# A change to a kernel

A Trainium2 kernel in raw Bass. Each change is traced through the code before it is run; then its result is given, and at the end why.

## The inputs

From the reference program:

~~~python
kernel_name = 'mk_perceiver_d1_seqx_r2_4f2c6f'
~~~

The reference program's inputs, by name, type and shape:

~~~text
x: float32 [8, 128, 512]
ctx_768: float32 [8, 2048, 384]
mask_BxS2_bk0: bool [8, 2048]
L0_xattn_W_q: float32 [512, 512]
L0_xattn_W_k: float32 [384, 512]
L0_xattn_W_v: float32 [384, 512]
L0_xattn_W_o: float32 [512, 512]
L0_xattn_b_o: float32 [512]
L0_attn_Wq: float32 [512, 1024]
L0_attn_Wkv: float32 [512, 2048]
L0_attn_Wo: float32 [1024, 512]
L0_ffn_w_gate: float32 [2048, 512]
L0_ffn_w_up: float32 [2048, 512]
L0_ffn_w_down: float32 [512, 2048]
~~~

## The kernel

This version passes the check below. Parts that the changes do not touch are left out, as marked.

~~~python
from contextlib import ExitStack
import concourse.bass as bass
from concourse import mybir
ALU = mybir.AluOpType
ACT = mybir.ActivationFunctionType
F32 = mybir.dt.float32
F32R = mybir.dt.float32r
BF16 = mybir.dt.bfloat16
I32 = mybir.dt.int32
U8 = mybir.dt.uint8
AX_X = mybir.AxisListType.X
P = 128
# ... lines 13 to 17 left out
START = 3
def kernel_body(nc, x, ctx_768, mask, xa_wq, xa_wk, xa_wv, xa_wo, xa_bo,
                                at_wq, at_wkv, at_wo, w_gate, w_up, w_down, out):
    B, N, D = x.shape
    S, CD = ctx_768.shape[1:]
    DK, CK = D // P, CD // P
    H, DH = xa_wq.shape[1] // 64, 64
    HD2 = at_wq.shape[1]
    PAIRS = HD2 // P
    OK = HD2 // P
# ... lines 28 to 32 left out
    G = N // 16
    PIECE = 1024
    SCALE = 1.0 / 8.0
    assert (N, D, B, H, DH, G, PAIRS) == (P, 512, 8, 8, 64, 8, 8)
    x_mid_dram = nc.dram_tensor("x_mid_dram", [B, N, D], F32, kind="Internal").ap()
    code_dram = nc.dram_tensor("code_dram", [1, B], I32, kind="Internal").ap()
    tern_dram = nc.dram_tensor("tern_dram", [G, P, 3 * PIECE], BF16, kind="Internal").ap()
    with ExitStack() as ctx:
        def sb(name, shape, dt=F32):
            return ctx.enter_context(nc.sbuf_tensor(name, shape, dt))
        ident = sb("ident", [P, P])
        ident_b = sb("ident_b", [P, P], BF16)
# ... lines 45 to 88 left out
        def at(name, kib, *dims, dt=F32):
            return nc.alloc_sbuf_tensor_at(name, [P, *dims], dt, offset=BASE + 1024 * kib)
        class Split:
            def __init__(self, name, kib, *dims):
                size = 4
                for d in dims:
                    size *= d
                self.hi = at(name + "_hi", kib, *dims, dt=F32R)
                self.lo = at(name + "_lo", kib + size // 1024, *dims, dt=F32R)
        x_all = at("x_all", 0, B, D)
# ... lines 99 to 103 left out
        kT = Split("kT", 100, DK, CHUNK)
        qT = Split("qT", 116, DK, P)
        onT = Split("onT", 120, DK, P)
        cx = at("cx", 124, CT, CD)
        v_sb = at("v_sb", 130, CT, D)
        probs = at("probs", 138, H, CHUNK)
        pT = at("pT", 154, 2, CHUNK)
        xo = at("xo", 158, D)
        xn_c = at("xn_c", 160, D)
        on_c = at("on_c", 162, D)
        o_all = at("o_all", 164, B, D)
        qT_all = at("qT_all", 180, DK, B * P)
        bo = at("bo", 196, D)
        wq = Split("wq", 164, DK, D)
        xnT_a = Split("xnT_a", 100, 2, D)
        xn_a = at("xn_a", 88, 2, D)
        q_a = at("q_a", 92, 2, D)
        wq_raw = at("wq_raw", 138, DK, D)
        wk_raw = at("wk_raw", 146, CK, D)
        wv_raw = at("wv_raw", 130, CK, D)
        wo_raw = at("wo_raw", 108, DK, D)
        mask_all = at("mask_all", 158, S, dt=U8)
        wv2_raw = at("wv2_raw", 180, DK, HD2)
        wv2 = Split("wv2", 88, DK, HD2)
        lnT_g = Split("lnT_g", 48, 2, D)
        absw = [at("absw0", 56, 3, PIECE), at("absw1", 68, 3, PIECE)]
        v_all = at("v_all", 124, G, HD2)
        wo2 = Split("wo2", 48, OK, D)
        wo2_raw = at("wo2_raw", 0, D)
        tern = at("tern", 2, 3 * PIECE, dt=BF16)
        o_T = at("o_T", 88, PAIRS, G * P)
# ... lines 135 to 138 left out
        p2 = [[p2_even[:, 0, :], p2_even[:, 1, :]], [p2_odd0[:], p2_odd1[:]]]
        pT2 = at("pT2", 168, 2, 512)
        wqk_raw = at("wqk_raw", 8, 2 * DK, P)
        wqk_even = Split("wqk_even", 80, 2 * DK, P)
        wqk_odd_hi = at("wqk_odd_hi", 12, 2 * DK, P, dt=F32R)
        wqk_odd_lo = at("wqk_odd_lo", 120, 2 * DK, P, dt=F32R)
        wqk_hi_of = [wqk_even.hi, wqk_odd_hi]
        wqk_lo_of = [wqk_even.lo, wqk_odd_lo]
# ... lines 147 to 160 stand in the diff
        bank_b = [b[:, :].bitcast(BF16) for b in bank]
        key_bank = [bank[0], bank[1], bank[2], bank[0]]
        value_bank = [bank[2], bank[0], bank[1], bank[2]]
        started = {}
        def sems(engine, names):
            made = [ctx.enter_context(nc.semaphore(n)) for n in names.split()]
            if engine:
# ... lines 168 to 176 stand in the diff
            "pe", "xnT_ps q_ps qT_ps cxT_ps kT_ps s_ps v_ps pT_ps pv_ps onT_ps lnT_ps xo_ps v2_ps mean_ps qk_ps "
            "s2_ps pT2_ps o2_ps y2_ps wT_ps xqT_ps g_ps u_ps hqT_ps y_ps")
        (wq_hi, wk_hi, wo_hi, xnT_hi, q_done, qT_hi, cxT_hi, kT_hi, v_done, p_done, alpha_done, pT_act, onT_hi, lnT_hi, xo_done,
         wv2_hi, lnTg_done, v2_act, wqk_hi, qT2_done, p2_done, pT2_act, tern_rounded, wo2_hi, oT_hi, wT_act,
         xq_done, xqT_done, sg_done, h_round, hq_done, hqT_done, y_scaled) = sems(
            "act", "wq_hi wk_hi wo_hi xnT_hi q_done qT_hi cxT_hi kT_hi v_done p_done alpha_done pT_act onT_hi lnT_hi xo_done "
            "wv2_hi lnTg_done v2_act wqk_hi qT2_done p2_done pT2_act tern_rounded wo2_hi oT_hi wT_act "
            "xq_done xqT_done sg_done h_round hq_done hqT_done y_scaled")
        (code_made, code_packed, flag_step, ln_step, var_a, xn_a_done, wq_lo, xnT_lo, qTall_done, unseen_done,
         qT_lo, bias_done, cxT_lo, kT_lo, cmax_done, negm_done, shift_done, update_step, l_done, pT_dve, o_done,
         rinv_done, on_done, onT_lo, lnT_lo, ln_step_c, var_c, xn_c_done, wv2_lo, absw_done, v2_dve, asum_done, mean_step,
         wscale_done, wqk_lo, kT2_done, amax2_done, nmax2_done, pT2_dve, rsum2_done, o2_done, tern_clipped, tern_done,
         wo2_lo, oT_lo, x2_done, wT_dve, ln_step_f, var_f, xr_done, h_done, habs_step, hscale_done, h_clip) = sems(
# ... lines 190 to 192 left out
            "wscale_done wqk_lo kT2_done amax2_done nmax2_done pT2_dve rsum2_done o2_done tern_clipped tern_done "
            "wo2_lo oT_lo x2_done wT_dve ln_step_f var_f xr_done h_done habs_step hscale_done h_clip")
        (rstd_a, wv_hi, w_lo, zeroed, biased, x_mid, rstd_c, pn_done, rstd_f, scales_done, down_scaled, y_done) = sems(
            "pool", "rstd_a wv_hi w_lo zeroed biased x_mid rstd_c pn_done rstd_f scales_done down_scaled y_done")
# ... lines 197 to 215 left out
        UNITS = 2 * PAIRS
        def of_groups(t, j, half):
            return t[:, j, 4 * half:4 * half + 4]
# ... lines 219 to 231 left out
        def tile_of(t, n):
            return t[:, bass.ds(within(n), 1), :].rearrange("p a d -> p (a d)")
# ... lines 234 to 239 left out
        def _(sp):
# ... lines 241 to 253 left out
            turned, read = sp.alloc_register("sp_turned"), sp.alloc_register("sp_read")
            sp.reg_mov(turned, START)
            sp.reg_mov(read, START)
            def load_chunk(first_key):
# ... lines 258 to 265 left out
                sp.dma_start(mask_row[:], mask_v[:, bass.ds(first_key, CHUNK)]).then_inc(mrow_in, 16)
# ... lines 267 to 275 left out
            sp.dma_start(wv2_raw[:], wkv_v[:, :, HD2:2 * HD2]).then_inc(wv2_in, 16)
            with sp.Fori(0, B) as b:
                sp.wait_ge(x_mid, START + b + 1)
                sp.dma_start(x_mid_dram[bass.ds(b, 1)].rearrange("a p d -> p (a d)"), tile_of(x_all, b)).then_inc(x_mid_out, 16)
            sp.wait_ge(lnT_lo, START + B)
            sp.wait_ge(x_mid_out, 16 * B)
            for g in range(G):
                if g >= 2:
                    sp.wait_ge(absw_done, START + g - 1)
                to = absw[g % 2]
                sp.dma_start(to[:, 0, :].rearrange("p (t i) -> p t i", t=2), gate_v[g]).then_inc(absw_in[g % 2], 16)
                sp.dma_start(to[:, 1, :].rearrange("p (t i) -> p t i", t=2), up_v[g]).then_inc(absw_in[g % 2], 16)
                sp.dma_start(to[:, 2, :].rearrange("p (t i) -> p t i", t=DK), down_v[g]).then_inc(absw_in[g % 2], 16)
                if g == 0:
                    sp.dma_start(wqk_raw[:, 0:DK, :], wq2_v[:, :, 0:P]).then_inc(wqk_in, 16)
                    sp.dma_start(wqk_raw[:, DK:2 * DK, :], wkv_v[:, :, 0:P]).then_inc(wqk_in, 16)
            def load_weights(piece, slot):
                to, piece = tern_raw[:, bass.ds(slot, 1), :].rearrange("p a n -> p (a n)"), bass.ds(piece, 1)
                for w, (view, t) in enumerate(((gate_v, 2), (up_v, 2), (down_v, DK))):
                    sp.dma_start(to[:, w * PIECE:(w + 1) * PIECE].rearrange("p (t i) -> p t i", t=t),
                                 view[piece].rearrange("a p t i -> p (a t) i")).then_inc(traw_in, 16)
            def pair_weights(column):
                sp.dma_start(wqk_raw[:, 0:DK, :], wq2_v[:, :, bass.ds(column, P)]).then_inc(wqk_in, 16)
                sp.dma_start(wqk_raw[:, DK:2 * DK, :], wkv_v[:, :, bass.ds(column, P)]).then_inc(wqk_in, 16)
            sp.wait_ge(wv2_lo, START + DK)
            load_weights(0, 0)
            sp.dma_start(wo2_raw[:], at_wo[0:P, :]).then_inc(wo2_in, 16)
            sp.wait_ge(traw_in, 48)
# ... lines 304 to 306 left out
            with sp.Fori(1, PAIRS - 1) as m:
                row, column, made = sp.snap(m * P), sp.snap(m * P + P), sp.snap(m - 1)
                ahead, slot, pieces_in = sp.snap(m + 1), sp.snap((m + 1) & 1), sp.snap(48 * (m + 1))
                sp.wait_ge(wqk_lo, START + m + 1)
                pair_weights(column)
                sp.wait_ge(wo2_lo, START + m)
                sp.dma_start(wo2_raw[:], at_wo[bass.ds(row, P), :]).then_inc(wo2_in, 16)
                sp.wait_ge(traw_in, pieces_in)
                sp.wait_ge(tern_done, START + m)
                sp.dma_start(tern_dram[bass.ds(made, 1)].rearrange("a p n -> p (a n)"), tern[:]).then_inc(tern_out, 16)
                load_weights(ahead, slot)
            sp.wait_ge(wo2_lo, START + PAIRS - 1)
# ... lines 319 to 342 stand in the diff
                sp.wait_ge(y_done, START + g + 1)
                sp.dma_start(out[:, bass.ds(first, 16), :],
                             x_all[:, bass.ds(tile, 1), :].rearrange("p a d -> p (a d)")).then_inc(y_out, 16)
            sp.wait_ge(y_out, 16 * G)
        @block.gpsimd
        def _(pool):
            start(pool, "pool")
            nc.gpsimd.memset(ident[:], 0.0).then_inc(const_step, 1)
            nc.gpsimd.memset(ident_b[:], 0.0).then_inc(const_step, 1)
            nc.gpsimd.memset(onehot[:], 0.0).then_inc(const_step, 1)
            nc.gpsimd.memset(block_mask[:], 0.0).then_inc(const_step, 1)
            nc.gpsimd.memset(ones[:], 1.0).then_inc(consts, 1)
            nc.gpsimd.memset(ones_b[:], 1.0).then_inc(consts, 1)
            nc.gpsimd.memset(neg_half[:], -0.5).then_inc(const_step, 1)
            for c in range(NC):
                nc.gpsimd.memset(weight4[:, c:c + 1], float(1 << c)).then_inc(consts, 1)
            for b in range(B):
                nc.gpsimd.memset(weight16[:, b:b + 1], float(2 ** (NC * (b % 4)))).then_inc(const_step, 1)
            pool.wait_ge(const_step, 5 + B)
            nc.gpsimd.memset(block_mask[0:16, :], -BIG).then_inc(const_step, 1)
            for m in (ident, ident_b):
                nc.gpsimd.affine_select(out=m[:], in_=m[:], compare_op=ALU.not_equal, fill=1.0, base=0,
                                        pattern=[[-1, P]], channel_multiplier=1).then_inc(consts, 1)
            v = onehot[0:16, :].rearrange("k (a q) -> k a q", q=16)
            nc.gpsimd.affine_select(out=v, in_=v, compare_op=ALU.not_equal, fill=1.0, base=0,
                                    pattern=[[0, P // 16], [-1, 16]], channel_multiplier=1).then_inc(consts, 1)
            pool.wait_ge(const_step, 6 + B)
            v = block_mask[0:16, :].rearrange("k (a q) -> k a q", q=16)
            nc.gpsimd.affine_select(out=v, in_=v, compare_op=ALU.not_equal, fill=0.0, base=0,
                                    pattern=[[0, CHUNK // 16], [-1, 16]], channel_multiplier=1).then_inc(consts, 1)
            def rsqrt(b, var, done):
                pool.wait_ge(var, START + b + 1)
                nc.gpsimd.tensor_tensor(rstd[:, bass.ds(within(b), 1)], var_eps[:, bass.ds(within(b), 1)], neg_half[:, 0:1], ALU.pow).then_inc(done, 1)
            def residual(b):
                pool.wait_ge(xo_done, START + b + 1)
                nc.gpsimd.tensor_tensor(settled_p[:], ones[:, 0:1], ones[:, 0:1], ALU.mult)
                nc.gpsimd.tensor_tensor(tile_of(x_all, b), tile_of(x_all, b), xo[:], ALU.add).then_inc(x_mid, 1)
# ... lines 380 to 382 left out
            def weights_low(raw, to):
                nc.gpsimd.tensor_tensor(to.lo[:], raw[:], f32(to.hi[:]), ALU.subtract).then_inc(w_lo, 1)
# ... lines 385 to 399 left out
            for b in range(B):
                nc.gpsimd.tensor_tensor(x_all[:, b, :], x_all[:, b, :], bo[:], ALU.add).then_inc(biased, 1)
# ... lines 402 to 448 left out
        def _(pe):
            start(pe, "pe")
            mm, tr = nc.tensor.matmul, nc.tensor.transpose
            def product(to, left, right, nk, waits=None):
                n = 0
                for a, b in (("hi", "hi"), ("lo", "hi"), ("hi", "lo")):
                    for k in range(nk):
                        if waits:
                            waits(a, b, k)
                        last = mm(to, left(k, a), right(k, b), start=(n == 0), stop=(n == 3 * nk - 1))
                        n += 1
                return last
            def part(split, which):
                return split.hi if which == "hi" else split.lo
            pe.wait_ge(consts, 10)
            def turn_x1(t, u):
                pe.wait_ge(xn_a_done, START + 2 * t + u + 1)
                pe.wait_ge(xnT_lo, START + 2 * t + u - 1)
                for k in range(DK):
                    last = tr(bank[u][:, k * P:(k + 1) * P], xn_a[:, u, k * P:(k + 1) * P], ident[:])
# ... lines 469 to 482 left out
            def turn_queries(t, u):
                pe.wait_ge(q_done, START + 2 * t + u + 1)
                pe.wait_ge(qTall_done, START + 2 * t + u - 1)
                for k in range(DK):
                    last = tr(bank[4 + u][:, k * P:(k + 1) * P], q_a[:, u, k * P:(k + 1) * P], ident[:])
# ... lines 488 to 506 left out
            def turn_context(n):
                pe.wait_ge(cx_in, 16 * n + 16)
                for i in range(CK):
                    pe.wait_ge(v_done, START + CT * n - CK + i + 1)
                    for t in range(CT):
                        last = tr(bank[i][:, t * P:(t + 1) * P], cx[:, t, i * P:(i + 1) * P], ident[:])
# ... lines 513 to 530 left out
            def chunk(b, n):
                ahead = pe.snap(n + 1)
                def scores(h):
# ... lines 534 to 541 left out
                    to = bank[3 + h % 2][:]
                    mm(to, ones_b[:], bias_row[:], start=True, stop=False)
                    for a, c in (("hi", "hi"), ("hi", "lo"), ("lo", "hi")):
                        last = mm(to, part(qT, a)[o:o + DH, h // 2, :], part(kT, c)[o:o + DH, h // 2, :],
                                  start=False, stop=(a == "lo"))
                    last.then_inc(s_ps, 1)
                def turn(h):
# ... lines 549 to 554 left out
                    for t in range(CT):
                        last = tr(bank[5 + h % 2][:, t * P:(t + 1) * P], probs[:, h, t * P:(t + 1) * P], ident[:])
                    last.then_inc(pT_ps, 1)
                def attend(h):
# ... lines 559 to 563 left out
                    for t in range(CT):
                        last = mm(bank[7][:, h * DH:(h + 1) * DH], pT[:, h % 2, t * P:(t + 1) * P],
# ... lines 566 to 590 left out
            def turn_output(b):
                pe.wait_ge(on_done, START + b + 1)
                for k in range(DK):
                    last = tr(bank[5][:, k * P:(k + 1) * P], on_c[:, k * P:(k + 1) * P], ident[:])
                last.then_inc(onT_ps, 1)
            def turn_norm(b):
                pe.wait_ge(xn_c_done, START + b + 1)
                pe.wait_ge(lnT_lo, START + b)
                for k in range(DK):
                    last = tr(bank[6][:, k * P:(k + 1) * P], xn_c[:, k * P:(k + 1) * P], ident[:])
                last.then_inc(lnT_ps, 1)
            def project_output(b):
                pe.wait_ge(xo_done, START + b)
                n = 0
                for a, c in (("hi", "hi"), ("hi", "lo"), ("lo", "hi")):
                    pe.wait_ge(onT_lo if a == "lo" else onT_hi, START + b + 1)
                    for k in range(DK):
                        last = mm(bank[7][:], part(onT, a)[:, k, :], part(wo, c)[:, k, :], start=(n == 0), stop=(n == 3 * DK - 1))
# ... lines 609 to 631 left out
            with pe.Fori(0, G // 2) as t:
                for u in range(2):
# ... lines 634 to 636 left out
                    for half in range(2):
                        product(bank[2 * u + half][:], lambda k, w: part(lnT_g, w)[:, u, k * P:(k + 1) * P],
                                lambda k, w: part(wv2, w)[:, k, half * 512:half * 512 + 512], DK).then_inc(v2_ps, 1)
# ... lines 640 to 643 left out
            def project(u, which):
                m, half = u // 2, u % 2
# ... lines 646 to 649 left out
                product(bank[which][:], lambda k, w: (wqk_hi_of if w == "hi" else wqk_lo_of)[m % 2][:, which * DK + k, :],
                        lambda k, w: part(ln_T, w)[:, k, half * 512:half * 512 + 512], DK).then_inc(qk_ps, 1)
            def scores2(u):
                half = u % 2
# ... lines 654 to 659 left out
                for g in range(4):
                    for j in range(2):
                        o = DH * j
                        last = mm(bank[2 + j][:, g * P:(g + 1) * P], qT2[o:o + DH, half, g * P:(g + 1) * P],
                                  kT2[o:o + DH, half, g * P:(g + 1) * P], start=False, stop=(g == 3))
                        if g == 3:
                            last.then_inc(s2_ps, 1)
            def turn2(u):
                for j in range(2):
                    pe.wait_ge(pn_done, START + 2 * u + j + 1)
                    if u:
                        pe.wait_ge(pT2_dve if j else pT2_act, START + u)
                    for g in range(4):
                        last = tr(bank[4 + j][:, g * P:(g + 1) * P], p2[u % 2][j][:, g * P:(g + 1) * P], ident[:])
                    last.then_inc(pT2_ps, 1)
            def attend2(u):
                m, half = u // 2, u % 2
                pe.wait_ge(pT2_act, START + u + 1)
                pe.wait_ge(pT2_dve, START + u + 1)
                if u >= 2:
                    pe.wait_ge(o2_done, START + u - 1)
                for g in range(4):
                    for j in range(2):
                        o = DH * j
                        last = mm(bank[6 + half][o:o + DH, g * P:(g + 1) * P], v_all[:, 4 * half + g, m * P + o:m * P + o + DH],
                                  pT2[:, j, g * P:(g + 1) * P], start=True, stop=True)
                last.then_inc(o2_ps, 1)
            for u in range(UNITS):
                project(u, 0)
                project(u, 1)
                if u >= 2:
                    attend2(u - 2)
# ... lines 692 to 722 stand in the diff
                for k in range(DK):
                    last = tr(bank_b[0][:, k * P:(k + 1) * P], xq[:, u, k * P:(k + 1) * P], ident_b[:])
                last.then_inc(xqT_ps, 1)
            def turn_h(n):
                pe.wait_ge(hqT_done, START + 2 * n)
                for half in range(2):
                    pe.wait_ge(hq_done, START + 2 * n + half + 1)
                    for k in range(8):
                        last = tr(bank_b[1 + half][:, k * P:(k + 1) * P],
                                  hq[:, (8 * half + k) * P:(8 * half + k + 1) * P], ident_b[:])
                    last.then_inc(hqT_ps, 1)
            def up_gate(n, u, columns):
                pe.wait_ge(xqT_done, START + n + 1)
                for c in columns:
                    for which, s, used in ((0, g_ps, sg_done), (1, u_ps, h_done)):
                        pe.wait_ge(used, START + FC * n + c - 1)
                        for k in range(DK):
                            last = mm(bank[3 + 2 * which + c % 2][:], xqT[:, u, k * P:(k + 1) * P],
                                      w_T[:, which, k, c * 512:c * 512 + 512], start=(k == 0), stop=(k == DK - 1))
                        last.then_inc(s, 1)
            def down(n):
                pe.wait_ge(hqT_done, START + 2 * n + 2)
                pe.wait_ge(y_scaled, START + n)
                for k in range(FK):
# ... lines 747 to 752 stand in the diff
            up_gate(1, 1, range(FC))
            turn_x(2, 0)
            with pe.Fori(1, G // 2) as t:
                for u in range(2):
                    m = 2 * t + u
                    up_gate(m, u, range(FC // 2))
# ... lines 759 to 770 left out
        def _(act):
            start(act, "act")
            cp, fn = nc.scalar.copy, nc.scalar.activation
            act.wait_ge(wq_in, 16)
            cp(wq.hi[:], wq_raw[:]).then_inc(wq_hi, 1)
            def x_high(t, u):
                act.wait_ge(xnT_ps, START + 2 * t + u + 1)
                act.wait_ge(q_ps, START + 2 * t + u - 1)
                cp(xnT_a.hi[:, u, :], bank[u][:]).then_inc(xnT_hi, 1)
            def q_copy(t, u):
                act.wait_ge(q_ps, START + 2 * t + u + 1)
                act.wait_ge(qT_ps, START + 2 * t + u - 1)
                cp(q_a[:, u, :], bank[2 + u][:]).then_inc(q_done, 1)
# ... lines 784 to 786 left out
            cp(wk.hi[:], wk_raw[:]).then_inc(wk_hi, 1)
            with act.Fori(1, B // 2) as t:
# ... lines 789 to 792 left out
            cp(wo.hi[:], wo_raw[:]).then_inc(wo_hi, 1)
# ... lines 794 to 800 left out
            def context_high(n):
                for i in range(CK):
                    act.wait_ge(cxT_ps, START + CK * n + i + 1)
                    cp(cxT.hi[:, i, :], bank[i][:]).then_inc(cxT_hi, 1)
            def key_high(n, g):
                act.wait_ge(kT_ps, START + DK * n + g + 1)
                cp(kT.hi[:, g, :], key_bank[g][:]).then_inc(kT_hi, 1)
            def value_copy(n, t):
                act.wait_ge(v_ps, START + CT * n + t + 1)
                cp(v_sb[:, t, :], value_bank[t][:]).then_inc(v_done, 1)
# ... lines 811 to 850 left out
            def norm_high(b):
                act.wait_ge(lnT_ps, START + b + 1)
                to = ln_T.hi[:].rearrange("p k (g i q) -> p k g i q", i=B, q=16)[:, :, :, bass.ds(within(b), 1), :]
# ... lines 854 to 891 left out
            def group_copy(g, u):
# ... lines 893 to 895 left out
                cp(lnT_g.lo[:, u, :].rearrange("p (k q) -> p k q", q=P), f32(ln_T.lo[:, :, tokens])).then_inc(lnTg_done, 1)
            def weights_high(m):
                act.wait_ge(wqk_in, 32 * m + 32)
                if m >= 2:
                    act.wait_ge(qk_ps, START + 4 * m - 4)
                cp(wqk_hi_of[m % 2][:], wqk_raw[:]).then_inc(wqk_hi, 1)
# ... lines 902 to 904 left out
            with act.Fori(0, G // 2) as t:
                for u in range(2):
                    g = 2 * t + u
                    act.wait_ge(v2_ps, START + 2 * g + 1)
                    cp(v_all[:, bass.ds(g, 1), 0:512].rearrange("p a n -> p (a n)"), bank[2 * u][:]).then_inc(v2_act, 1)
                    group_copy(g + 2, u)
            def query_copy(u):
                act.wait_ge(qk_ps, START + 2 * u + 1)
                if u >= 2:
                    act.wait_ge(s2_ps, START + 2 * u - 2)
                cp(qT2[:, u % 2, :], bank[0][:]).then_inc(qT2_done, 1)
            def exp2(u, j):
                act.wait_ge(nmax2_done, START + 2 * u + j + 1)
                if u >= 2:
                    act.wait_ge(pT2_ps, START + 2 * u - 3 + j)
                for g in range(4):
                    a = 4 * (u % 2) + g
                    last = fn(p2[u % 2][j][:, g * P:(g + 1) * P], bank[2 + j][:, g * P:(g + 1) * P], ACT.Exp,
                              bias=nmax2[:, j, g:g + 1], scale=SCALE, accum_out=sum2[:, j, a:a + 1])
                last.then_inc(p2_done, 1)
            def prob_copy(u):
                act.wait_ge(pT2_ps, START + 2 * u + 1)
                if u:
                    act.wait_ge(o2_ps, START + u)
                cp(pT2[:, 0, :], bank[4][:]).then_inc(pT2_act, 1)
            def ternary_round(m, w):
                act.wait_ge(tern_clipped, START + 3 * m + w + 1)
                piece = raw_piece(m, w)
                made = fn(piece, piece, ACT.Copy, bias=ROUND, scale=wscale[:, w:w + 1])
                if w == 2:
                    made.then_inc(tern_rounded, 1)
            def output_weights_high(m):
                act.wait_ge(wo2_in, 16 * m + 16)
                if m:
                    act.wait_ge(wo2_lo, START + m)
                cp(wo2.hi[:, m, :], wo2_raw[:]).then_inc(wo2_hi, 1)
            act.wait_ge(v2_act, START + G)
            for u in range(UNITS):
                m, half = u // 2, u % 2
# ... lines 944 to 949 left out
                    exp2(u - 1, 1)
                if half == 0:
                    ternary_round(m, 0)
                    ternary_round(m, 1)
                else:
                    ternary_round(m, 2)
# ... lines 956 to 982 stand in the diff
                fn(xq[:, u, :], xn_f[:, u, :], ACT.Copy, bias=-ROUND).then_inc(xq_done, 1)
            def x_copy(n, u):
                act.wait_ge(xqT_ps, START + n + 1)
                cp(xqT[:, u, :], bank_b[0][:, 0:D]).then_inc(xqT_done, 1)
            def silu(n, u, c):
                act.wait_ge(g_ps, START + FC * n + c + 1)
# ... lines 989 to 992 left out
            def rounded_h(n, u, half):
                act.wait_ge(hscale_done, START + n + 1)
                h = h_f[:, u, half * F // 2:(half + 1) * F // 2]
                fn(h, h, ACT.Copy, bias=ROUND, scale=qs[:, u, 7:8]).then_inc(h_round, 1)
            def quantised_h(n, u, half):
                act.wait_ge(h_clip, START + 2 * n + half + 1)
                act.wait_ge(hqT_ps, START + 2 * n)
                of = slice(half * F // 2, (half + 1) * F // 2)
                fn(hq[:, of], h_f[:, u, of], ACT.Copy, bias=-ROUND).then_inc(hq_done, 1)
            def h_copy(n, half):
                act.wait_ge(y_ps, START + n)
                act.wait_ge(hqT_ps, START + 2 * n + half + 1)
                cp(hqT[:, half * 1024:half * 1024 + 1024], bank_b[1 + half]).then_inc(hqT_done, 1)
# ... lines 1006 to 1010 left out
            def mlp_tile(n, u, last_y=None, next_x=None):
# ... lines 1012 to 1017 left out
                if not (isinstance(n, int) and n < 2):
                    h_copy(n - 2, 0)
                silu(n, u, 2)
                if not (isinstance(n, int) and n < 2):
                    h_copy(n - 2, 1)
                silu(n, u, 3)
                if not (isinstance(n, int) and n < 1):
# ... lines 1025 to 1034 stand in the diff
            quantised_h(0, 0, 0)
            quantised_h(0, 0, 1)
            with act.Fori(1, G // 2) as t:
                def around_first():
                    with act.If(t > 1):
                        scaled_y(2 * t - 3, 1)
                    quantised_x(2 * t + 1, 1)
                def around_second():
                    scaled_y(2 * t - 2, 0)
                    with act.If(t < G // 2 - 1):
                        quantised_x(2 * t + 2, 0)
                def next_first():
                    x_copy(2 * t + 1, 1)
                def next_second():
                    with act.If(t < G // 2 - 1):
                        x_copy(2 * t + 2, 0)
# ... lines 1051 to 1061 left out
            for half in range(2):
                quantised_h(G - 1, 1, half)
# ... lines 1064 to 1068 left out
        def _(dve):
            start(dve, "dve")
            ts, tt, red, tc = nc.vector.tensor_scalar, nc.vector.tensor_tensor, nc.vector.tensor_reduce, nc.vector.tensor_copy
# ... lines 1072 to 1077 left out
            def low(to, of, hi):
                return tt(to, of, f32(hi), ALU.subtract)
# ... lines 1080 to 1089 left out
            def x_low(t, u):
                dve.wait_ge(xnT_hi, START + 2 * t + u + 1)
                low(xnT_a.lo[:, u, :], bank[u][:], xnT_a.hi[:, u, :]).then_inc(xnT_lo, 1)
# ... lines 1093 to 1281 left out
            with dve.Fori(0, G // 2) as t:
                for u in range(2):
# ... lines 1284 to 1288 left out
                    tc(v_all[:, bass.ds(g, 1), 512:1024].rearrange("p a n -> p (a n)"), bank[2 * u + 1][:]).then_inc(v2_dve, 1)
            def weights_low(m):
                dve.wait_ge(wqk_hi, START + m + 1)
                low(wqk_lo_of[m % 2][:], wqk_raw[:], wqk_hi_of[m % 2][:]).then_inc(wqk_lo, 1)
# ... lines 1293 to 1295 left out
            red(asum3[:], asum[:].rearrange("p g w -> p w g"), AX_X, ALU.add).then_inc(asum_done, 1)
# ... lines 1297 to 1301 left out
            def key_copy2(u):
                dve.wait_ge(qk_ps, START + 2 * u + 2)
# ... lines 1304 to 1306 left out
            def top2(u, j):
                dve.wait_ge(s2_ps, START + 2 * u + j + 1)
                red(amax2[:, j, :], bank[2 + j][:].rearrange("p (g q) -> p g q", q=P), AX_X, ALU.max).then_inc(amax2_done, 1)
                dve.wait_ge(amax2_done, START + 2 * u + j + 1)
                ts(nmax2[:, j, :], amax2[:, j, :], -SCALE, None, ALU.mult).then_inc(nmax2_done, 1)
            def total2(u, j):
                dve.wait_ge(p2_done, START + 2 * u + j + 1)
                nc.vector.reciprocal(of_groups(rsum2, j, u % 2), of_groups(sum2, j, u % 2)).then_inc(rsum2_done, 1)
            def prob_copy2(u):
                dve.wait_ge(pT2_ps, START + 2 * u + 2)
                if u:
                    dve.wait_ge(o2_ps, START + u)
                tc(pT2[:, 1, :], bank[5][:]).then_inc(pT2_dve, 1)
            def output2(u):
                m, half = u // 2, u % 2
                dve.wait_ge(o2_ps, START + u + 1)
                tc(o_T[:, m, half * 512:half * 512 + 512], bank[6 + half][:]).then_inc(o2_done, 1)
            def ternary_clip(m, w):
                dve.wait_ge(traw_in, 48 * m + 48)
                ts(raw_piece(m, w), raw_piece(m, w), wmean[:, w:w + 1], nmean[:, w:w + 1], ALU.min, ALU.max).then_inc(tern_clipped, 1)
            def ternary_finish(m):
                dve.wait_ge(tern_rounded, START + m + 1)
                if m:
                    dve.wait_ge(tern_out, 16 * m)
                ts(tern[:], tern_raw[:, m % 2, :], -ROUND, None, ALU.add).then_inc(tern_done, 1)
            def output_weights_low(m):
                dve.wait_ge(wo2_hi, START + m + 1)
                low(wo2.lo[:, m, :], wo2_raw[:], wo2.hi[:, m, :]).then_inc(wo2_lo, 1)
            dve.wait_ge(v2_dve, START + G)
            for u in range(UNITS):
                m, half = u // 2, u % 2
                if u:
                    top2(u - 1, 0)
                    top2(u - 1, 1)
                if u >= 2:
                    prob_copy2(u - 2)
                if half == 0:
                    for w in range(3):
                        ternary_clip(m, w)
                if u:
                    total2(u - 1, 0)
                key_copy2(u)
                if u:
# ... lines 1350 to 1368 stand in the diff
                settle()
                own(dve, ln_step_f, 7 * n, nc.vector.bn_aggr(mv[:, u, :], stats[:, u, :]), 2)
                ts(var_eps[:, bass.ds(within(n), 1)], mv[:, u, 1:2], EPS, None, ALU.add).then_inc(var_f, 1)
            def ln_b(n, u):
                one = lambda ins, i: own(dve, ln_step_f, 7 * n, ins, i)
                dve.wait_ge(rstd_f, START + n + 1)
                dve.wait_ge(xq_done, START + n - 1)
                one(ts(xn_f[:, u, :], tile_of(x_all, n), mv[:, u, 0:1], rstd[:, bass.ds(within(n), 1)], ALU.subtract, ALU.mult), 3)
                red(qs[:, u, 0:1], xn_f[:, u, :], AX_X, ALU.max, apply_absolute_value=True).then_inc(ln_step_f, 1)
            def ln_c(n, u):
                one = lambda ins, i: own(dve, ln_step_f, 7 * n, ins, i)
                dve.wait_ge(ln_step_f, START + 7 * n + 4)
                one(ts(qs[:, u, 1:2], qs[:, u, 0:1], CLIP, 1.0 / 127.0, ALU.max, ALU.mult), 5)
# ... lines 1382 to 1409 stand in the diff
                dve.wait_ge(u_ps, START + FC * n + c + 1)
                if c == 0:
                    dve.wait_ge(scales_done, START + 2 * n + 2)
                    dve.wait_ge(hq_done, START + 2 * n - 2)
                stt(h_f[:, u, c * 512:c * 512 + 512], bank[5 + c % 2][:], qs[:, u, 4:5], sg[:, c % 2, :],
                    ALU.mult, ALU.mult).then_inc(h_done, 1)
# ... lines 1416 to 1425 left out
            def clip_h(n, u, half):
                dve.wait_ge(h_round, START + 2 * n + half + 1)
                h = h_f[:, u, half * F // 2:(half + 1) * F // 2]
                ts(h, h, ROUND - 128.0, ROUND + 127.0, ALU.max, ALU.min).then_inc(h_clip, 1)
            def mlp_tile(n, u, first, ahead):
                hidden(n, u, 0)
                ahead(ln_a)
# ... lines 1433 to 1435 left out
                ahead(ln_b)
# ... lines 1437 to 1441 left out
                ahead(ln_c)
            mlp_tile(0, 0, True, lambda step: step(2, 0))
            mlp_tile(1, 1, False, lambda step: step(3, 1))
            with dve.Fori(1, G // 2) as t:
# ... lines 1446 to 1473 left out
~~~

## The check

Each version is built for the chip and then run in the instruction-level simulator with its race detector on. The run must end, and the outputs must be finite and agree with the reference within bounds. A version can fail by a data race, a semaphore race, a deadlock, NaN or inf, wrong values, a read of memory that it has not written, or a refusal by the build. The simulator fills memory that was never written with NaN and refuses most reads of bytes that still belong to an earlier tile.

## Change 1, to the kernel above

~~~diff
--- before.py
+++ after.py
@@ -147,14 +147,15 @@
         tern_raw = at("tern_raw", 172, 2, 3 * PIECE)
         w_T = at("w_T", 16, 2, DK, F, dt=BF16)
         wd_T = at("wd_T", 124, FK, D, dt=BF16)
-        tstage = at("tstage", 140, 2, 3 * PIECE, dt=BF16)
-        oT = Split("oT", 160, 2, HD2)
+        tstage = at("tstage", 172, 2, 3 * PIECE, dt=BF16)
+        oT_hi_of = [at("oT0_hi", 80, HD2, dt=F32R), at("oT1_hi", 184, HD2, dt=F32R)]
+        oT_lo_of = [at("oT0_lo", 84, HD2, dt=F32R), at("oT1_lo", 188, HD2, dt=F32R)]
         h_f = at("h_f", 48, 2, F)
         hq = at("hq", 64, F, dt=BF16)
         hqT = at("hqT", 68, F, dt=BF16)
-        xn_f = at("xn_f", 180, 2, D)
-        xq = at("xq", 76, 2, D, dt=BF16)
-        xqT = at("xqT", 78, 2, D, dt=BF16)
+        xn_f = at("xn_f", 192, 2, D)
+        xq = at("xq", 120, 2, D, dt=BF16)
+        xqT = at("xqT", 122, 2, D, dt=BF16)
         sg = at("sg", 80, 2, 512)
         y_s = at("y_s", 84, D)
         bank = [ctx.enter_context(nc.psum_tensor(f"bank{i}", [P, 512], F32)) for i in range(8)]
@@ -168,9 +169,9 @@
                 started.setdefault(engine, []).extend(made)
             return made
         (x_in0, x_in1, x_in, wq_in, wk_in, wv_in, wo_in, bo_in, mask_in, code_out, code_in, cx_in, mrow_in, x_mid_out, wv2_in,
-         absw_in0, absw_in1, xg_in, wqk_in, wo2_in, traw_in, tern_out, tst_in0, tst_in1, y_out, consts, const_step) = sems(
+         absw_in0, absw_in1, xg_in0, xg_in1, wqk_in, wo2_in, traw_in, tern_out, tst_in0, tst_in1, y_out, consts, const_step) = sems(
             None, "x_in0 x_in1 x_in wq_in wk_in wv_in wo_in bo_in mask_in code_out code_in cx_in mrow_in x_mid_out wv2_in "
-            "absw_in0 absw_in1 xg_in wqk_in wo2_in traw_in tern_out tst_in0 tst_in1 y_out consts const_step")
+            "absw_in0 absw_in1 xg_in0 xg_in1 wqk_in wo2_in traw_in tern_out tst_in0 tst_in1 y_out consts const_step")
         absw_in, tst_in = [absw_in0, absw_in1], [tst_in0, tst_in1]
         (xnT_ps, q_ps, qT_ps, cxT_ps, kT_ps, s_ps, v_ps, pT_ps, pv_ps, onT_ps, lnT_ps, xo_ps, v2_ps, mean_ps, qk_ps,
          s2_ps, pT2_ps, o2_ps, y2_ps, wT_ps, xqT_ps, g_ps, u_ps, hqT_ps, y_ps) = sems(
@@ -319,24 +320,26 @@
             sp.dma_start(wo2_raw[:], at_wo[(PAIRS - 1) * P:PAIRS * P, :]).then_inc(wo2_in, 16)
             sp.wait_ge(tern_done, START + PAIRS - 1)
             sp.dma_start(tern_dram[PAIRS - 2], tern[:]).then_inc(tern_out, 16)
+            def load_ternary(n):
+                sp.dma_start(tstage[:, n % 2, :], tern_dram[n]).then_inc(tst_in[n % 2], 16)
+            def gather(g, landed):
+                sp.dma_start(x_all[:, g, :], x_mid_dram[:, 16 * g:16 * g + 16, :]).then_inc(landed, 16)
+            sp.wait_ge(tern_out, 16 * (PAIRS - 2))
+            load_ternary(0)
+            load_ternary(1)
+            sp.wait_ge(qk_ps, START + 2 * UNITS)
+            for g in range(4, G):
+                gather(g, xg_in1)
+            sp.wait_ge(wo2_lo, START + PAIRS)
+            gather(0, xg_in0)
             sp.wait_ge(tern_done, START + PAIRS)
             sp.dma_start(tern_dram[PAIRS - 1], tern[:]).then_inc(tern_out, 16)
-            sp.wait_ge(o2_ps, START + UNITS)
             sp.wait_ge(tern_out, 16 * PAIRS)
-            def load_ternary(piece, u, turned):
-                sp.wait_ge(wT_ps, turned)
-                sp.dma_start(tstage[:, u, :], tern_dram[bass.ds(piece, 1)].rearrange("a p n -> p (a n)")).then_inc(tst_in[u], 16)
-            for u in range(2):
-                load_ternary(u, u, START)
-            sp.wait_ge(wo2_lo, START + PAIRS)
-            for b in range(B):
-                sp.dma_start(x_all[16 * b:16 * b + 16, :, :],
-                             x_mid_dram[b].rearrange("(g q) d -> q g d", q=16)).then_inc(xg_in, 16)
-            with sp.Fori(1, G // 2) as t:
-                pieces = [sp.snap(2 * t + u) for u in range(2)]
-                turned = sp.snap(START + 6 * t)
-                for u in range(2):
-                    load_ternary(pieces[u], u, turned)
+            for g in range(1, 4):
+                gather(g, xg_in0)
+            for n in range(2, G):
+                sp.wait_ge(wT_ps, START + 3 * (n - 1))
+                load_ternary(n)
             with sp.Fori(0, G) as g:
                 first = sp.snap(16 * g)
                 tile = sp.snap(g)
@@ -692,31 +695,49 @@
                 scores2(u)
                 if u:
                     turn2(u - 1)
-            turn2(UNITS - 1)
+            def turn2_last(j):
+                u = UNITS - 1
+                pe.wait_ge(pn_done, START + 2 * u + j + 1)
+                pe.wait_ge(pT2_dve if j else pT2_act, START + u)
+                for g in range(4):
+                    last = tr(bank[4 + j][:, g * P:(g + 1) * P], p2[u % 2][j][:, g * P:(g + 1) * P], ident[:])
+                last.then_inc(pT2_ps, 1)
+            def turn_weights(n, w):
+                if w == 0:
+                    pe.wait_ge(tst_in[n % 2], 16 * (n // 2) + 16)
+                if n:
+                    pe.wait_ge(wT_dve if w == 1 else wT_act, START + (n if w == 1 else 2 * n))
+                to = bank_b[(0, 1, 4)[w] if n == 0 else (5, 1, 6)[w]]
+                for j in range(8):
+                    if w < 2:
+                        i = (j % 4) * 2 + j // 4
+                    else:
+                        i = (j % 2) * 4 + j // 2
+                    last = tr(to[:, i * P:(i + 1) * P], tstage[:, n % 2, w * PIECE + j * P:w * PIECE + (j + 1) * P], ident_b[:])
+                last.then_inc(wT_ps, 1)
+            def project_out(n):
+                pe.wait_ge(oT_lo, START + n + 1)
+                if n >= 2:
+                    pe.wait_ge(x2_done, START + n - 1)
+                product(bank[2 + n % 2][:], lambda k, w: (oT_hi_of if w == "hi" else oT_lo_of)[n % 2][:, k * P:(k + 1) * P],
+                        lambda k, w: part(wo2, w)[:, k, :], OK).then_inc(y2_ps, 1)
+            turn_weights(0, 0)
+            turn_weights(0, 1)
             attend2(UNITS - 2)
+            turn2_last(0)
+            pe.wait_ge(wo2_lo, START + PAIRS)
+            project_out(0)
+            turn2_last(1)
+            project_out(1)
             attend2(UNITS - 1)
-            pe.wait_ge(wo2_lo, START + PAIRS)
-            pe.wait_ge(o2_done, START + UNITS)
-            with pe.Fori(0, G // 2) as t:
-                for u in range(2):
-                    n = 2 * t + u
-                    pe.wait_ge(tst_in[u], 16 * t + 16)
-                    for w in range(3):
-                        pe.wait_ge(wT_dve if w == 1 else wT_act, START + (n if w == 1 else 2 * n))
-                        for j in range(8):
-                            if w < 2:
-                                i = (j % 4) * 2 + j // 4
-                            else:
-                                i = (j % 2) * 4 + j // 2
-                            last = tr(bank_b[4 + w][:, i * P:(i + 1) * P],
-                                      tstage[:, u, w * PIECE + j * P:w * PIECE + (j + 1) * P], ident_b[:])
-                        last.then_inc(wT_ps, 1)
-                    pe.wait_ge(oT_lo, START + n + 1)
-                    pe.wait_ge(x2_done, START + 2 * t)
-                    product(bank[2 + u][:], lambda k, w: part(oT, w)[:, u, k * P:(k + 1) * P],
-                            lambda k, w: part(wo2, w)[:, k, :], OK).then_inc(y2_ps, 1)
-            pe.wait_ge(wT_act, START + 2 * G)
-            pe.wait_ge(wT_dve, START + G)
+            turn_weights(0, 2)
+            for n in range(1, G - 1):
+                for w in range(3):
+                    turn_weights(n, w)
+                if n < G - 2:
+                    project_out(n + 1)
+            for w in range(3):
+                turn_weights(G - 1, w)
             def turn_x(n, u):
                 pe.wait_ge(xq_done, START + n + 1)
                 pe.wait_ge(xqT_done, START + n)
@@ -747,6 +768,9 @@
                     last = mm(bank[7][:], hqT[:, k * P:(k + 1) * P], wd_T[:, k, :], start=(k == 0), stop=(k == FK - 1))
                 last.then_inc(y_ps, 1)
             turn_x(0, 0)
+            project_out(G - 1)
+            pe.wait_ge(wT_act, START + 2 * G)
+            pe.wait_ge(wT_dve, START + G)
             pe.wait_ge(x2_done, START + G)
             up_gate(0, 0, range(FC))
             turn_x(1, 1)
@@ -956,27 +980,31 @@
                     if m < PAIRS - 1:
                         weights_high(m + 1)
                     output_weights_high(m)
+            def out_high(n):
+                act.wait_ge(o2_done, START + (UNITS if n >= 4 else UNITS - 1))
+                if n >= 2:
+                    act.wait_ge(y2_ps, START + n - 1)
+                cp(oT_hi_of[n % 2][:].rearrange("p (k q) -> p k q", q=P), o_T[:, :, n * P:(n + 1) * P]).then_inc(oT_hi, 1)
+            def gate_copy(n):
+                act.wait_ge(wT_ps, START + 3 * n + 1)
+                cp(w_T[:, 0, :, n * 256:(n + 1) * 256], bank_b[0 if n == 0 else 5].rearrange("p (k c) -> p k c", k=DK)).then_inc(wT_act, 1)
+            def down_copy(n):
+                act.wait_ge(wT_ps, START + 3 * n + 3)
+                cp(wd_T[:, 2 * n:2 * n + 2, :].rearrange("p j c -> p (j c)"), bank_b[4 if n == 0 else 6]).then_inc(wT_act, 1)
             prob_copy(UNITS - 2)
             exp2(UNITS - 1, 0)
+            out_high(0)
             exp2(UNITS - 1, 1)
+            out_high(1)
+            gate_copy(0)
             prob_copy(UNITS - 1)
-            act.wait_ge(o2_done, START + UNITS)
-            def out_high(n, u):
-                act.wait_ge(y2_ps, START + n - 1)
-                cp(oT.hi[:, u, :].rearrange("p (k q) -> p k q", q=P), o_T[:, :, bass.ds(n * P, P)]).then_inc(oT_hi, 1)
-            def weights_copy(n):
-                act.wait_ge(wT_ps, START + 3 * n + 1)
-                cp(w_T[:, 0, :, bass.ds(n * 256, 256)], bank_b[4].rearrange("p (k c) -> p k c", k=DK)).then_inc(wT_act, 1)
-                act.wait_ge(wT_ps, START + 3 * n + 3)
-                cp(wd_T[:, bass.ds(2 * n, 2), :].rearrange("p j c -> p (j c)"), bank_b[6]).then_inc(wT_act, 1)
-            for u in range(2):
-                out_high(u, u)
-            with act.Fori(0, G // 2 - 1) as t:
-                for u in range(2):
-                    weights_copy(2 * t + u)
-                    out_high(2 * t + u + 2, u)
-            for u in range(2):
-                weights_copy(G - 2 + u)
+            out_high(2)
+            down_copy(0)
+            for n in range(1, G - 1):
+                if n < G - 2:
+                    out_high(n + 2)
+                gate_copy(n)
+                down_copy(n)
             def quantised_x(n, u):
                 act.wait_ge(xr_done, START + n + 1)
                 act.wait_ge(xqT_ps, START + n - 1)
@@ -1025,10 +1053,12 @@
                     rounded_h(n - 1, 1 - u, 1)
                 if next_x:
                     next_x()
+            quantised_x(0, 0)
+            gate_copy(G - 1)
+            down_copy(G - 1)
+            x_copy(0, 0)
             act.wait_ge(y2_ps, START + G)
-            quantised_x(0, 0)
             quantised_x(1, 1)
-            x_copy(0, 0)
             mlp_tile(0, 0)
             x_copy(1, 1)
             mlp_tile(1, 1, lambda: quantised_x(2, 0), lambda: x_copy(2, 0))
@@ -1350,19 +1380,10 @@
                     total2(u - 1, 1)
                 if u >= 2:
                     output2(u - 2)
-                if half == 1:
+                if half == 1 and m < PAIRS - 1:
                     ternary_finish(m)
-                    if m < PAIRS - 1:
-                        weights_low(m + 1)
+                    weights_low(m + 1)
                     output_weights_low(m)
-            top2(UNITS - 1, 0)
-            top2(UNITS - 1, 1)
-            prob_copy2(UNITS - 2)
-            total2(UNITS - 1, 0)
-            total2(UNITS - 1, 1)
-            output2(UNITS - 2)
-            prob_copy2(UNITS - 1)
-            output2(UNITS - 1)
             def ln_a(n, u):
                 settle()
                 own(dve, ln_step_f, 7 * n, nc.vector.bn_stats(stats[:, u, :], tile_of(x_all, n)), 1)
@@ -1382,28 +1403,48 @@
                 one(nc.vector.reciprocal(qs[:, u, 2:3], qs[:, u, 1:2]), 6)
                 one(ts(xn_f[:, u, :], xn_f[:, u, :], qs[:, u, 2:3], 127.0, ALU.mult, ALU.min), 7)
                 ts(xn_f[:, u, :], xn_f[:, u, :], -128.0, ROUND, ALU.max, ALU.add).then_inc(xr_done, 1)
-            def project_tile(t, u, meanwhile=None):
-                n = 2 * t + u
+            def out_low(n):
+                dve.wait_ge(oT_hi, START + n + 1)
+                low(oT_lo_of[n % 2][:].rearrange("p (k q) -> p k q", q=P), o_T[:, :, n * P:(n + 1) * P],
+                    oT_hi_of[n % 2][:].rearrange("p (k q) -> p k q", q=P)).then_inc(oT_lo, 1)
+            def up_copy(n):
                 dve.wait_ge(wT_ps, START + 3 * n + 2)
-                tc(w_T[:, 1, :, bass.ds(n * 256, 256)], bank_b[5].rearrange("p (k c) -> p k c", k=DK)).then_inc(wT_dve, 1)
-                if meanwhile:
-                    meanwhile()
-                dve.wait_ge(xg_in, 16 * B)
+                tc(w_T[:, 1, :, n * 256:(n + 1) * 256], bank_b[1].rearrange("p (k c) -> p k c", k=DK)).then_inc(wT_dve, 1)
+            def x2(n):
+                dve.wait_ge(xg_in0 if n < 4 else xg_in1, 16 * 4)
                 dve.wait_ge(y2_ps, START + n + 1)
-                tt(tile_of(x_all, n), tile_of(x_all, n), bank[2 + u][:], ALU.add).then_inc(x2_done, 1)
-            def out_low(n, u):
-                dve.wait_ge(oT_hi, START + n + 1)
-                low(oT.lo[:, u, :].rearrange("p (k q) -> p k q", q=P), o_T[:, :, bass.ds(n * P, P)],
-                    oT.hi[:, u, :].rearrange("p (k q) -> p k q", q=P)).then_inc(oT_lo, 1)
-            for u in range(2):
-                out_low(u, u)
-            with dve.Fori(0, G // 2 - 1) as t:
-                for u in range(2):
-                    project_tile(t, u)
-                    out_low(2 * t + u + 2, u)
-            dve.wait_ge(x2_done, START + G - 2)
-            project_tile(G // 2 - 1, 0, lambda: (ln_a(0, 0), ln_b(0, 0), ln_c(0, 0)))
-            project_tile(G // 2 - 1, 1, lambda: (ln_a(1, 1), ln_b(1, 1), ln_c(1, 1)))
+                tt(x_all[:, n, :], x_all[:, n, :], bank[2 + n % 2][:], ALU.add).then_inc(x2_done, 1)
+            top2(UNITS - 1, 0)
+            prob_copy2(UNITS - 2)
+            top2(UNITS - 1, 1)
+            output_weights_low(PAIRS - 1)
+            total2(UNITS - 1, 0)
+            output2(UNITS - 2)
+            out_low(0)
+            total2(UNITS - 1, 1)
+            out_low(1)
+            ternary_finish(PAIRS - 1)
+            up_copy(0)
+            prob_copy2(UNITS - 1)
+            x2(0)
+            out_low(2)
+            output2(UNITS - 1)
+            for n in range(1, G - 1):
+                x2(n)
+                if n < G - 2:
+                    out_low(n + 2)
+                up_copy(n)
+                if n == G - 3:
+                    dve.wait_ge(x2_done, START + 1)
+                    ln_a(0, 0)
+                    ln_b(0, 0)
+                    ln_c(0, 0)
+            up_copy(G - 1)
+            dve.wait_ge(x2_done, START + 2)
+            ln_a(1, 1)
+            ln_b(1, 1)
+            ln_c(1, 1)
+            x2(G - 1)
             dve.wait_ge(x2_done, START + G)
             def hidden(n, u, c):
                 dve.wait_ge(sg_done, START + FC * n + c + 1)
~~~

### Trace

**Step 1. Hunks in order.**
- Layout: `tstage` to 172; `oT` becomes `oT0_hi/lo` at 80/84 and `oT1_hi/lo` at 184/188; `xn_f` to 192, `xq` to 120, `xqT` to 122.
- Semaphores: `xg_in` splits into `xg_in0` and `xg_in1`.
- SP: early `load_ternary(0/1)`, per-tile `gather`, unrolled later loads.
- PE: unrolled tail with `turn2_last`, `turn_weights` (banks 0, 1, 4, then 5, 1, 6) and `project_out` (banks 2, 3).
- PE, next: `project_out(G - 1)` and the wT waits move after `turn_x(0, 0)`.
- ACT: `out_high`, `gate_copy`, `down_copy` interleaved with the last attention unit.
- ACT, next: `quantised_x(0, 0)` before the last weight copies.
- DVE: at m=7 the loop skips `ternary_finish` and `output_weights_low`; both move to the tail.
- DVE, next: `out_low`, `up_copy`, `x2` and the layer norms in a new order.

**Step 2. Byte ranges, in KiB.** `tern_raw` is 2 x 3072 x 4 bytes: slot 0 at 172-184, slot 1 at 184-196. `tstage` is 12 KiB, 172-184. `oT0` takes 80-88, over `wqk_even`. `oT1_hi` takes 184-188 and `oT1_lo` 188-192. `xn_f` takes 192-196. `xq` and `xqT` take 120-124, over `wqk_odd_lo`. So `tstage` lies on slot 0, while `oT1` and `xn_f` lie on slot 1.

**Step 3. Does `load_ternary(0)` overwrite a live piece?** Before it SP waits `tern_done, START + PAIRS - 1`, so piece 6, the last in slot 0, is finished. The wait `tern_out >= 96` comes with a seventh store in flight. However, `ternary_finish(6)` already waited for 96 before its `tern_done`, and store 6 was issued only after that. Mixed increments cannot satisfy the wait early.

**Step 4. Gathers.** Tiles 4..7 occupy 8-16, over `wqk_raw` and `wqk_odd_hi`. `qk_ps, START + 32` means all projections have completed. Tile 0 occupies 0-2, over `wo2_raw`, and `wo2_lo, START + 8` covers it. Tiles 1..3 occupy 2-8, over `tern`, and follow `tern_out, 128`, which is all eight stores. Each xg semaphore receives four DMAs, 64 in all, matching `16 * 4`. The source [8,16,512] gives partition 16b+q, the same mapping as before. The output store already pairs the same two shapes in the other direction.

**Step 5. PE tail banks.** `turn_weights(0,0)` and `turn_weights(0,1)` write banks 0 and 1 with no bank wait for n=0. Their last readers are the copies to `qT2` and `kT2`, whose results `scores2(15)` uses; its waits are in left-out lines. Bank 2 for `project_out(0)` was read by `top2(15,0)` and `exp2(15,0)`, and `pn_done` 31 in `turn2_last(0)` follows both. Bank 3 is covered the same way by 32. Bank 4 for `turn_weights(0,2)` comes after `attend2(15)`, which waited for `pT2_act` 16. `wd_T` at 124 overlaps `v_all`, but `down_copy(0)` waits for `wT_ps` 3, after `attend2(15)` on PE, and matmuls complete in program order.

**Step 6. Does the tail deadlock?** `attend2(14)` needs `prob_copy(14)` and `prob_copy2(14)`, and neither depends on it. `output2(14)` then raises `o2_done` to 15. That releases `out_high(0)`, then `out_low(0)`, then `project_out(0)`. `exp2(15,1)` follows `out_high(0)` on ACT, and `total2(15,1)` follows `out_low(0)` on DVE; no cycle appears. `x2(0)` needs gathers 1..3, hence `tern_done` 8, and `ternary_finish(7)` precedes it on DVE.

**Step 7. Is slot 1 free when `oT1` is written?** Piece 7 is loaded with `slot = (m + 1) & 1`, m=6, so slot 1, 184-196. Its last reader is
`ts(tern[:], tern_raw[:, m % 2, :], -ROUND, None, ALU.add)` with m=7. The DVE order is now:
`out_low(0)`, `total2(UNITS - 1, 1)`, `out_low(1)`, `ternary_finish(PAIRS - 1)`.

`out_low(1)` waits for `oT_hi, START + 2`, so ACT's `out_high(1)` has written 184-188 by then. `out_low(1)` itself writes 188-192. Only after these does `ternary_finish(7)` read 184-196. Its first 1024 floats, the rounded gate piece, are now high parts of `o_T`; the next 1024, the up piece, are low parts. Could the finish run earlier? It stands later on a strict FIFO engine, and no other call handles m=7, since the loop has `if half == 1 and m < PAIRS - 1`. The overwrite is certain.

**Step 8. Is that pair ordered?** The ACT write is ordered before the read through `oT_hi`. The DVE write to 188-192 is not. `ternary_finish(7)` waits for `tern_rounded` 8 and `tern_out` 112; the first comes from ACT's rounding and the second from earlier stores. Neither follows completion of `out_low(1)`. The two instructions are adjacent with no settle or own-semaphore wait between them. The Trainium skill's VectorE page, on the DRAIN, says it does not make a same-engine read-after-write safe. The kernel guards such pairs elsewhere, as with `dve.wait_ge(amax2_done, ...)` before `nmax2`. So an unordered write and read meet on 188-192.

**Step 9. Remaining places.** `load_ternary(2)` waits for `wT_ps` 3, so tile 0 is fully turned. `turn_weights(n,0)` waits for `wT_act` 2n before reusing bank 5 or 6. Its `tst_in` values 16, 32, 48, 64 match four loads per slot. `project_out(7)` after `turn_x(0,0)` needs `xq_done` 1, which comes from `ln_c(0,0)` at n=5 with no need of `y2_ps` 8. `xn_f` is written long after `ternary_finish(7)`. These close.

**Step 10. Weighing.** One fault dominates: `oT1` is placed on piece 7's buffer before that piece is consumed. It would corrupt gate and up weights, giving wrong values at the end. Before any comparison, the race detector should meet the adjacent DVE write and read of 188-192 with no semaphore between them. The forecast is a data race, with wrong values as the next possibility if the detector takes same-engine order as enough.

Verdict before the run: it fails with a data race (chance of passing: 4 in 100).

### Result

The version failed with a data race.

~~~text
RaceCondition: Single-core race (core 0)
READ(tern_raw_110) without proper synchronization with prior op WRITE(oT1_lo_117) which is DVE instruction #649, but this READ is only synchronized with DVE instructions through #646.
Prior Instruction I-5562 : DVE TensorTensor wait:S[oT_hi]>=5 out=[dt.float32r@oT1_lo_117_set:[[1024, 128], [1, 1024]]] in=[dt.float32@o_T_99_set+128:[[8192, 128], [1024, 8], [1, 128]], dt.float32@oT1_hi_115_set:[[1024, 128], [1, 1024]]] op=AluOpType.subtract  update:S[oT_lo]++1
Current Instruction I-5565 : DVE TensorScalarPtr wait:S[tern_out]>=112 out=[dt.bfloat16@tern_98_set:[[3072, 128], [1, 3072]]] in=[dt.float32@tern_raw_110_set+3072:[[6144, 128], [1, 3072]], -12582912] op0=AluOpType.add reverse0=False op1=AluOpType.bypass reverse1=False apply_transpose=False is_tensor_scalar_addr=False is_scalar_tensor_tensor=False is_tensor_tensor_scan=False negate_second_output=False  update:S[tern_done]++1
~~~

## Trying a fix

Steps 7 and 8 found this: the message's READ of `tern_raw` is `ternary_finish(PAIRS - 1)`, the prior WRITE of `oT1_lo` is `out_low(1)`. The finish must come first, and `out_high(1)` must wait for its completion; this keeps the new layout.

~~~diff
--- before.py
+++ after.py
@@ -983,4 +983,6 @@
             def out_high(n):
                 act.wait_ge(o2_done, START + (UNITS if n >= 4 else UNITS - 1))
+                if n == 1:
+                    act.wait_ge(tern_done, START + PAIRS)
                 if n >= 2:
                     act.wait_ge(y2_ps, START + n - 1)
@@ -1423,6 +1425,6 @@
             out_low(0)
             total2(UNITS - 1, 1)
+            ternary_finish(PAIRS - 1)
             out_low(1)
-            ternary_finish(PAIRS - 1)
             up_copy(0)
             prob_copy2(UNITS - 1)
~~~

`out_high(1)` now starts after piece 7 is consumed, and `out_low(1)` follows it through `oT_hi`, so both writes are ordered after the read. The new wait closes no cycle: the finish needs earlier rounding, earlier stores and `total2(15, 1)`, whose `exp2(15, 1)` precedes `out_high(1)` on ACT. The remaining risk is a later fault that the stop hid, likely in an overlap with a left-out buffer. A pass is expected. Chance of passing: 83 in 100.

The patched version passed the check.

The patched version passed, so the simulator meets no race, deadlock or wrong value in it; it was not run on a chip. The patch cures the fault: the writer waits until piece 7 is consumed. In change 1 `out_high(1)` came before `ternary_finish(PAIRS - 1)`; it now waits for it. The finish could stand earlier in the DVE tail, with the same wait on ACT; that was not run. The two hunks were run only together.

## Why change 1 failed

The rule is that new bytes may be written only after the old buffer's last reader has read the old ones. The overlap comes from the code; that program order on one engine does not make the read after the write safe comes from the message and the Trainium skill's VectorE page. Before the change, `oT` at 160-176 did not reach slot 1, and the finish stood inside the loop, ahead of every write of `oT`.

A chip would be harmed (not run). The high parts are ordered before the read and have already replaced the gate piece, so piece 7 is spoiled whether the read finds old or new low parts.

The trace in hindsight. The forecast was right. Step 7 decided it by finding piece 7 in slot 1 and the new writes ahead of its last reader; step 8 found the unordered pair that the message names.

Step 5 rests partly on left-out lines: the `scores2` waits and whatever raises `pn_done`. Its doubt about banks 0 and 1 stayed open there; the patched version keeps that order and passed, so in the simulator the doubt is settled, though not for a chip. The corrupted weights of step 7 are not a separate fault: they come from the same overlap in time, which the patched version removes. The wrong values themselves were not seen, since the checker stopped at the race.

To carry over. When a buffer is moved onto space that another buffer is expected to have left, find the old buffer's last reader, in the slot that its last trip uses, and check that it stands before the first new write in the reordered code and that its completion is ordered before that write.
